# A first full Bass version of the one-layer ViT tower: patch embedding, masked attention with layer norms, and an expert-choice MoE with one-hot gather and scatter

A Trainium2 kernel in raw Bass, reviewed for correctness before it was run.

## The reference

~~~python
import numpy as np
import jax
import jax.numpy as jnp
def _softmax(x, axis=-1):
    return jax.nn.softmax(x, axis=axis)
def _gelu(x):
    return jax.nn.gelu(x, approximate=True)
def _silu(x):
    return jax.nn.silu(x)
def _sigmoid(x):
    return jax.nn.sigmoid(x)
def _layernorm(x, axis=-1, eps=1e-05):
    m = jnp.mean(x, axis=axis, keepdims=True)
    v = jnp.var(x, axis=axis, keepdims=True)
    return (x - m) / jnp.sqrt(v + eps)
def _scatter_add(tgt, idx, src, axis=0):
    return tgt.at[idx].add(src)
def _segment_sum(src, seg, n):
    return jax.ops.segment_sum(src, seg, n)
kernel_name = 'mk_vit_tower_cls_d1_tok_img512_r4_bdc53b'
def setup_inputs(seed: int=0):
    np.random.seed(seed)
    _w = jnp.asarray
    def _rec_inputs():
        import jax
        import jax.numpy as jnp
        _rk = jax.random.key(seed)
        x = -0.000356955 + 1 * jax.random.normal(jax.random.fold_in(_rk, 1), (16, 3, 96, 96), jnp.float32)
        cls_tok = 0.02 * jax.random.normal(jax.random.fold_in(_rk, 5), (1, 1, 128), jnp.float32)
        return (x, cls_tok)
    x, cls_tok = _rec_inputs()
    def _L0_tok_setup():
        import jax, jax.numpy as jnp
        import numpy as np
        key = jax.random.key(seed)
        k1, k2, k3 = jax.random.split(key, 3)
        B, C, H, W = (128, 3, 224, 224)
        E, p = (128, 16)
        K = C * p * p
        img = jax.random.normal(k1, (B, C, H, W), dtype=jnp.float32)
        w = jax.random.normal(k2, (E, K), dtype=jnp.float32) * (1.0 / np.sqrt(K))
        b = jax.random.normal(k3, (E,), dtype=jnp.float32)
        return {'img': img, 'w': w, 'b': b, 'patch_size': p}
    _L0_tok_all = _L0_tok_setup()
    _L0_tok_in = {k: v for k, v in _L0_tok_all.items() if k in ('w', 'b')}
    del _L0_tok_all
    def _L0_attn_setup():
        import jax, jax.numpy as jnp
        import numpy as np
        B, S, D = (8, 512, 128)
        HEADS = 8
        DEPTH = D // HEADS
        SCALE = DEPTH ** (-0.5)
        LN_EPS = 0.001
        key = jax.random.key(seed)
        ks = jax.random.split(key, 9)
        def w(k, shape, scale=0.02):
            return jax.random.normal(k, shape, dtype=jnp.float32) * scale
        return {'x': jax.random.normal(ks[0], (B, S, D), dtype=jnp.float32), 'Wq': w(ks[1], (D, D)), 'bq': jnp.zeros((D,), jnp.float32), 'Wk': w(ks[2], (D, D)), 'bk': jnp.zeros((D,), jnp.float32), 'Wv': w(ks[3], (D, D)), 'bv': jnp.zeros((D,), jnp.float32), 'Wo': w(ks[4], (D, D)), 'bo': jnp.zeros((D,), jnp.float32), 'gamma': jnp.ones((D,), jnp.float32), 'beta': jnp.zeros((D,), jnp.float32)}
    _L0_attn_all = _L0_attn_setup()
    _L0_attn_in = {k: v for k, v in _L0_attn_all.items() if k in ('Wq', 'bq', 'Wk', 'bk', 'Wv', 'bv', 'Wo', 'bo', 'gamma', 'beta')}
    del _L0_attn_all
    def _L0_ffn_setup():
        import jax, jax.numpy as jnp
        import numpy as np
        B, L, H, E, F, C = (8, 2048, 128, 8, 256, 2)
        key = jax.random.key(seed)
        ks = jax.random.split(key, 4)
        x = jax.random.normal(ks[0], (B, L, H), jnp.float32)
        Wg = jax.random.normal(ks[1], (H, E), jnp.float32) * H ** (-0.5)
        W1 = jax.random.normal(ks[2], (E, H, F), jnp.float32) * H ** (-0.5)
        b1 = jnp.zeros((E, F), jnp.float32)
        W2 = jax.random.normal(ks[3], (E, F, H), jnp.float32) * F ** (-0.5)
        b2 = jnp.zeros((E, H), jnp.float32)
        return {'x': x, 'Wg': Wg, 'W1': W1, 'b1': b1, 'W2': W2, 'b2': b2}
    _L0_ffn_all = _L0_ffn_setup()
    _L0_ffn_in = {k: v for k, v in _L0_ffn_all.items() if k in ('Wg', 'W1', 'b1', 'W2', 'b2')}
    del _L0_ffn_all
    return {'x': x, 'cls_tok': cls_tok, 'L0_tok_w': _L0_tok_in['w'], 'L0_tok_b': _L0_tok_in['b'], 'L0_attn_Wq': _L0_attn_in['Wq'], 'L0_attn_bq': _L0_attn_in['bq'], 'L0_attn_Wk': _L0_attn_in['Wk'], 'L0_attn_bk': _L0_attn_in['bk'], 'L0_attn_Wv': _L0_attn_in['Wv'], 'L0_attn_bv': _L0_attn_in['bv'], 'L0_attn_Wo': _L0_attn_in['Wo'], 'L0_attn_bo': _L0_attn_in['bo'], 'L0_attn_gamma': _L0_attn_in['gamma'], 'L0_attn_beta': _L0_attn_in['beta'], 'L0_ffn_Wg': _L0_ffn_in['Wg'], 'L0_ffn_W1': _L0_ffn_in['W1'], 'L0_ffn_b1': _L0_ffn_in['b1'], 'L0_ffn_W2': _L0_ffn_in['W2'], 'L0_ffn_b2': _L0_ffn_in['b2']}
def reference(x, cls_tok, L0_tok_w, L0_tok_b, L0_attn_Wq, L0_attn_bq, L0_attn_Wk, L0_attn_bk, L0_attn_Wv, L0_attn_bv, L0_attn_Wo, L0_attn_bo, L0_attn_gamma, L0_attn_beta, L0_ffn_Wg, L0_ffn_W1, L0_ffn_b1, L0_ffn_W2, L0_ffn_b2):
    import jax
    import jax.numpy as jnp
    def _L0_tok_ref(img, w, b, patch_size):
        import jax, jax.numpy as jnp
        import numpy as np
        B, C, H, W = img.shape
        p = patch_size
        Hp, Wp = (H // p, W // p)
        S = Hp * Wp
        patches = img.reshape(B, C, Hp, p, Wp, p)
        patches = patches.transpose(0, 2, 4, 1, 3, 5).reshape(B, S, C * p * p)
        out = jnp.einsum('bsk,ek->bse', patches, w) + b
        return out
    def _L0_attn_ref(x, Wq, bq, Wk, bk, Wv, bv, Wo, bo, gamma, beta):
        import jax, jax.numpy as jnp
        import numpy as np
        B, S, D = (8, 512, 128)
        HEADS = 8
        DEPTH = D // HEADS
        SCALE = DEPTH ** (-0.5)
        LN_EPS = 0.001
        q = jax.nn.relu(x @ Wq + bq) * SCALE
        k = jax.nn.relu(x @ Wk + bk)
        v = jax.nn.relu(x @ Wv + bv)
        scores = jnp.einsum('bsd,btd->bst', q, k)
        attn = jax.nn.softmax(scores, axis=-1)
        ctx = jnp.einsum('bst,btd->bsd', attn, v)
        out = jax.nn.relu(ctx @ Wo + bo)
        mu = jnp.mean(out, axis=-1, keepdims=True)
        var = jnp.var(out, axis=-1, keepdims=True)
        return (out - mu) * jax.lax.rsqrt(var + LN_EPS) * gamma + beta
    def _L0_ffn_ref(x, Wg, W1, b1, W2, b2):
        import jax, jax.numpy as jnp
        import numpy as np
        B, L, H, E, F, C = (8, 2048, 128, 8, 256, 2)
        b, l, h = x.shape
        e = Wg.shape[1]
        k = min(max(int(l * C / e), 1), l)
        S = jax.nn.softmax(x @ Wg, axis=-1)
        St = jnp.swapaxes(S, 1, 2)
        G, I = jax.lax.top_k(St, k)
        ex = jnp.take_along_axis(x[:, None], I[..., None], axis=2)
        hmid = jax.nn.gelu(jnp.einsum('bekh,ehf->bekf', ex, W1) + b1[None, :, None, :], approximate=False)
        out = jnp.einsum('bekf,efh->bekh', hmid, W2) + b2[None, :, None, :]
        vals = G[..., None] * out
        new_x = jnp.zeros_like(x).at[jnp.arange(b)[:, None, None], I].add(vals)
        return new_x
    h = _L0_tok_ref(x, L0_tok_w, L0_tok_b, 16)
    h = jnp.concatenate([jnp.broadcast_to(cls_tok, (h.shape[0], 1, h.shape[2])), h], axis=1)
    h = h + _L0_attn_ref(_layernorm(h, axis=-1), L0_attn_Wq, L0_attn_bq, L0_attn_Wk, L0_attn_bk, L0_attn_Wv, L0_attn_bv, L0_attn_Wo, L0_attn_bo, L0_attn_gamma, L0_attn_beta)
    h = h + _L0_ffn_ref(_layernorm(h, axis=-1), L0_ffn_Wg, L0_ffn_W1, L0_ffn_b1, L0_ffn_W2, L0_ffn_b2)
    return h
_drawn_inputs = setup_inputs
def setup_inputs(seed=0):
    import zlib
    import numpy as np
    out = dict(_drawn_inputs(seed))
    spreads = {'L0_attn_bq': (0.0, 0.8),
     'L0_attn_bk': (0.0, 0.8),
     'L0_attn_bv': (0.0, 0.1),
     'L0_attn_bo': (0.0, 0.1),
     'L0_attn_gamma': (1.0, 0.2),
     'L0_attn_beta': (0.0, 0.1),
     'L0_ffn_b1': (0.0, 0.527),
     'L0_ffn_b2': (0.0, 0.382)}
    factors = {'cls_tok': 6.506, 'L0_attn_Wq': 8.0, 'L0_attn_Wk': 8.0}
    for name, (base, spread) in spreads.items():
        noise = np.random.default_rng([zlib.crc32(name.encode()), seed]).standard_normal(out[name].shape)
        drawn = base * np.exp(spread * noise) if base else spread * noise
        out[name] = jnp.asarray(drawn.astype(out[name].dtype))
    for name, factor in factors.items():
        out[name] = (out[name] * factor).astype(out[name].dtype)
    return out
~~~

## The kernel

A first version; none has passed the check yet.

The kernel packs three 37-token images into each tile of 111 rows and pipelines six tiles through patch embedding, pre-norm, single-head attention with a block mask, post-norm and gating across all engines. Two groups of three tiles then run the MoE: the top nine tokens per expert are found with max8, a match-replace and one further maximum. A running count turns the choice into one-hot matrices that gather and scatter by matmul. Biases enter PSUM through bf16 selector matmuls over a three-part split that keeps fp32 precision, and every cross-engine dependency is a hand-written semaphore.

~~~python
import numpy as np
import concourse.bass as bass
from concourse import mybir
from contextlib import ExitStack
B, C, IMG, PATCH, D = 16, 3, 96, 16, 128
HP = IMG // PATCH
S = HP * HP + 1
KCH = C * PATCH * PATCH // 128
E, F = 8, 256
FCH = F // 128
TOPK = min(max(int(S * 2 / E), 1), S)
SCALE = 16 ** -0.5
EPS_PRE, EPS_ATTN = 1e-5, 1e-3
TILE_B = 3
TILES = -(-B // TILE_B)
NB = [min(TILE_B, B - TILE_B * t) for t in range(TILES)]
NT = [n * S for n in NB]
P = TILE_B * S
SL = TILE_B * TOPK
GROUP_T = 3
GROUPS = TILES // GROUP_T
NS = [sum(NB[GROUP_T * g:GROUP_T * (g + 1)]) * TOPK for g in range(GROUPS)]
EH = E // 2
BANK = 512
EC_PER_BANK = 6
EC_BANKS = -(-E * FCH // EC_PER_BANK)
MASK_OFF = -2.0 ** 100
I_TOK, I_CLS, I_Q, I_K, I_V, I_O, I_B1 = range(7)
I_B2 = I_B1 + E * FCH
ITEMS = I_B2 + E
C_ID, C_PART, C_IOTA, C_FEND = 0, 128, 131, 131 + SL
H_SEL, H_TOK, H_ML, H_MR, H_END = 0, ITEMS, ITEMS + P, ITEMS + 2 * P, ITEMS + 3 * P
def constants():
    cf = np.zeros((128, C_FEND), np.float32)
    cf[:, C_ID:C_ID + 128] = np.eye(128)
    for p in range(3 * ITEMS):
        cf[p, C_PART + p % 3] = SCALE if p // 3 == I_Q else 1.0
    cf[:, C_IOTA:C_IOTA + SL] = np.arange(1, SL + 1)
    ch = np.zeros((128, H_END), np.float32)
    for p in range(3 * ITEMS):
        ch[p, H_SEL + p // 3] = 1.0
    tok = np.arange(P)
    for s in range(3):
        ch[3 * I_TOK + s, H_TOK:H_TOK + P] = tok % S != 0
        ch[3 * I_CLS + s, H_TOK:H_TOK + P] = tok % S == 0
    for b in range(TILE_B):
        ch[b, H_ML:H_ML + P] = tok // S == b
        ch[b, H_MR:H_MR + P] = np.where(tok // S == b, 0.0, MASK_OFF)
    return cf, ch
def vit_block(nc, patches, w_tok, bias_rows, const_f, const_h, w_qkvo, w_gate, gamma, beta, w1, w2, out):
    f32, bf16 = mybir.dt.float32, mybir.dt.bfloat16
    ALU, ACT, AX = mybir.AluOpType, mybir.ActivationFunctionType, mybir.AxisListType
    ctx = ExitStack()
    with ctx:
        def sb(name, shape, dt=f32):
            return ctx.enter_context(nc.sbuf_tensor(name, shape, dt))
        def sem(name):
            return ctx.enter_context(nc.semaphore(name))
        xp = [sb(f"xp{t}", [128, KCH * NT[t]]) for t in range(TILES)]
        wt = sb("wt", [128, KCH * D])
        braw = sb("braw", [128, D])
        bhi, bmid = sb("bhi", [128, D], bf16), sb("bmid", [128, D], bf16)
        bres1, bres2 = sb("bres1", [128, D]), sb("bres2", [128, D])
        bsum1, bsum2 = sb("bsum1", [128, D]), sb("bsum2", [128, D])
        biases = sb("biases", [128, D], bf16)
        cf = sb("cf", [128, C_FEND])
        chf = sb("chf", [128, H_END])
        ch = sb("ch", [128, H_END], bf16)
        wqkvo = sb("wqkvo", [128, 4 * D])
        wqs = sb("wqs", [128, D])
        wg = sb("wg", [128, E])
        gam, bet = sb("gam", [P, D]), sb("bet", [P, D])
        w1s = sb("w1s", [128, E, F])
        w2s = sb("w2s", [128, E, FCH, D])
        stats = sb("stats", [P, TILES, 3, 6])
        mv = sb("mv", [P, TILES, 3, 2])
        vareps, rstd, power = sb("vareps", [P, TILES, 3]), sb("rstd", [P, TILES, 3]), sb("power", [P, 1])
        hn, hb, hnT = sb("hn", [P, TILES, D]), sb("hb", [P, TILES, D]), sb("hnT", [128, TILES, P])
        qk = sb("qk", [128, TILES, 2 * P])
        v = sb("v", [P, TILES, D])
        nmax, esum, erec = sb("nmax", [P, TILES]), sb("esum", [P, TILES]), sb("erec", [P, TILES])
        prob, attn = sb("prob", [P, TILES, P]), sb("attn", [P, TILES, P])
        attnT, ctxT = sb("attnT", [P, TILES, P]), sb("ctxT", [128, TILES, P])
        o, og, h1 = sb("o", [P, TILES, D]), sb("og", [P, TILES, D]), sb("h1", [P, TILES, D])
        xn, xnT = sb("xn", [P, TILES, D]), sb("xnT", [128, TILES, P])
        gnmax, gexp = sb("gnmax", [P, TILES]), sb("gexp", [P, TILES, E])
        gsum, grec = sb("gsum", [P, TILES]), sb("grec", [P, TILES])
        G = sb("G", [P, TILES, E])
        R = GROUP_T * E
        GT = [sb(f"GT{g}", [R, P]) for g in range(GROUPS)]
        top8 = [sb(f"top8_{g}", [R, TILE_B, 8]) for g in range(GROUPS)]
        ninth = [sb(f"ninth{g}", [R, TILE_B, 8]) for g in range(GROUPS)]
        left8 = [sb(f"left8_{g}", [R, P]) for g in range(GROUPS)]
        left9 = [sb(f"left9_{g}", [R, P]) for g in range(GROUPS)]
        chosen = [sb(f"chosen{g}", [R, P]) for g in range(GROUPS)]
        count = [sb(f"count{g}", [R, P]) for g in range(GROUPS)]
        slotT = [sb(f"slotT{g}", [R, P]) for g in range(GROUPS)]
        slot = [sb(f"slot{g}", [P, R]) for g in range(GROUPS)]
        pick = [sb(f"pick{g}", [P, R * SL]) for g in range(GROUPS)]
        wpick = [sb(f"wpick{g}", [P, R * SL]) for g in range(GROUPS)]
        exT = [sb(f"exT{g}", [128, E, NS[g]]) for g in range(GROUPS)]
        hid = [sb(f"hid{g}", [128, E * FCH, NS[g]]) for g in range(GROUPS)]
        yT = [sb(f"yT{g}", [128, R * SL]) for g in range(GROUPS)]
        y = [sb(f"y{g}", [EH * SL, GROUP_T * 2, D]) for g in range(GROUPS)]
        put = [sb(f"put{g}", [EH * SL, GROUP_T * 2, P]) for g in range(GROUPS)]
        res = sb("res", [P, TILES, D])
        warm = sb("warm", [1, 8])
        bank = [ctx.enter_context(nc.psum_tensor(f"bank{i}", [128, BANK], f32)) for i in range(8)]
        in_x = [sem(f"in_x{t}") for t in range(TILES)]
        in_wt, in_bias, in_cf, in_ch, in_qkvo, in_wg = (sem(n) for n in (
            "in_wt", "in_bias", "in_cf", "in_ch", "in_qkvo", "in_wg"))
        in_gb, in_w1, in_w2, out_done = sem("in_gb"), sem("in_w1"), sem("in_w2"), sem("out_done")
        dve_done = sem("dve_done")
        biases_ready, ch_ready, wqs_ready = sem("biases_ready"), sem("ch_ready"), sem("wqs_ready")
        fills_ready = sem("fills_ready")
        mv_ready = [sem(f"mv_ready{i}") for i in range(3)]
        vareps_ready = [sem(f"vareps_ready{i}") for i in range(3)]
        rstd_ready = [sem(f"rstd_ready{i}") for i in range(3)]
        power_ready = sem("power_ready")
        h_mm, hn_ready, h_used = sem("h_mm"), sem("hn_ready"), sem("h_used")
        hnT_mm, hnT_sb, qk_mm, qk_sb, v_mm, v_sb = (sem(n) for n in (
            "hnT_mm", "hnT_sb", "qk_mm", "qk_sb", "v_mm", "v_sb"))
        s_mm, nmax_ready, prob_ready, attn_ready = (sem(n) for n in ("s_mm", "nmax_ready", "prob_ready", "attn_ready"))
        attnT_mm, attnT_sb, ctx_mm, ctx_sb = (sem(n) for n in ("attnT_mm", "attnT_sb", "ctx_mm", "ctx_sb"))
        o_mm, o_sb, xn_ready, xnT_mm, xnT_sb = (sem(n) for n in ("o_mm", "o_sb", "xn_ready", "xnT_mm", "xnT_sb"))
        lg_mm, gnmax_ready, gexp_ready = sem("lg_mm"), sem("gnmax_ready"), sem("gexp_ready")
        G_ready, GT_mm, slotT_ready, slot_mm, pick_ready = (sem(n) for n in (
            "G_ready", "GT_mm", "slotT_ready", "slot_mm", "pick_ready"))
        wpick_ready, ex_mm, ex_sb = sem("wpick_ready"), sem("ex_mm"), sem("ex_sb")
        hid_mm, hid_sb, y_mm, yT_sb = sem("hid_mm"), sem("hid_sb"), sem("y_mm"), sem("yT_sb")
        yt_mm, y_sb, put_mm, put_sb = sem("yt_mm"), sem("y_sb"), sem("put_mm"), sem("put_sb")
        res_mm, res_ready = sem("res_mm"), sem("res_ready")
        ident = cf[:, C_ID:C_ID + 128]
        def sel(item, n):
            return ch[:, H_SEL + item:H_SEL + item + 1].broadcast_to([128, n])
        def sel_blocks(item, k, n):
            return ch[:, H_SEL + item:H_SEL + item + k].unsqueeze(2).broadcast_to([128, k, n])
        def group(t):
            return t // GROUP_T, t % GROUP_T
        def blocks(g):
            return [(i, GROUP_T * g + i) for i in range(GROUP_T)]
        def spans(g):
            full = sum(NB[GROUP_T * g + i] == TILE_B for i in range(GROUP_T))
            return [(0, full, SL)] + [(i, 1, NB[GROUP_T * g + i] * TOPK) for i in range(full, GROUP_T)]
        def slot_cols(buf, i, k, w):
            return buf[:, i * E * SL:i * E * SL + k * E * w].rearrange("p (r w) -> p r w", w=w)
        def half_cols(i, h, w):
            return slice(i * E * SL + h * EH * w, i * E * SL + (h + 1) * EH * w)
        def ec_blocks(n):
            return [(k, min(EC_PER_BANK, E * FCH - k)) for k in range(0, E * FCH, EC_PER_BANK)][n]
        block = ctx.enter_context(nc.Block())
        @block.sync
        def _(sp):
            sp.dma_start(braw[:, :], bias_rows).then_inc(in_bias, 16)
            sp.dma_start(wt[:, :], w_tok).then_inc(in_wt, 16)
            sp.dma_start(xp[0][:, :], patches[:, 0:KCH * NT[0]]).then_inc(in_x[0], 16)
            sp.dma_start(cf[:, :], const_f).then_inc(in_cf, 16)
            sp.dma_start(wqkvo[:, :], w_qkvo).then_inc(in_qkvo, 16)
            for t in range(1, TILES):
                at = KCH * sum(NT[:t])
                sp.dma_start(xp[t][:, :], patches[:, at:at + KCH * NT[t]]).then_inc(in_x[t], 16)
            sp.dma_start(w1s[:, :, :], w1).then_inc(in_w1, 16)
            sp.dma_start(w2s[:, :, :, :], w2).then_inc(in_w2, 16)
            for t in range(TILES):
                sp.wait_ge(res_ready, t + 1)
                at = sum(NT[:t])
                sp.dma_start(out[at:at + NT[t], :], res[0:NT[t], t, :]).then_inc(out_done, 16)
            sp.wait_ge(out_done, 16 * TILES)
        @block.gpsimd
        def _(pool):
            nc.gpsimd.memset(gexp[:, :, :], 0.0).then_inc(fills_ready, 1)
            nc.gpsimd.memset(gsum[:, :], 1.0).then_inc(fills_ready, 1)
            for g in range(GROUPS):
                nc.gpsimd.memset(ninth[g][:, :, :], -1.0).then_inc(fills_ready, 1)
            nc.gpsimd.memset(power[:, :], -0.5).then_inc(power_ready, 1)
            pool.wait_ge(power_ready, 1)
            def inv_std(t, which, eps):
                pool.wait_ge(mv_ready[which], t + 1)
                nc.gpsimd.tensor_scalar(vareps[0:NT[t], t, which:which + 1], mv[0:NT[t], t, which, 1:2],
                                        eps, None, ALU.add).then_inc(vareps_ready[which], 1)
                pool.wait_ge(vareps_ready[which], t + 1)
                nc.gpsimd.tensor_tensor(rstd[0:NT[t], t, which:which + 1], vareps[0:NT[t], t, which:which + 1],
                                        power[0:NT[t], :], ALU.pow).then_inc(rstd_ready[which], 1)
            for step in range(TILES + 2):
                if step < TILES:
                    inv_std(step, 0, EPS_PRE)
                if 0 <= step - 2 < TILES:
                    inv_std(step - 2, 1, EPS_ATTN)
                    inv_std(step - 2, 2, EPS_PRE)
            for g in range(GROUPS):
                pool.wait_ge(pick_ready, g + 1)
                for i, k, w in spans(g):
                    last = nc.gpsimd.tensor_tensor(
                        slot_cols(wpick[g], i, k, w), slot_cols(pick[g], i, k, w),
                        G[:, GROUP_T * g + i:GROUP_T * g + i + k, :].rearrange("p t e -> p (t e)").unsqueeze(2)
                        .broadcast_to([P, k * E, w]), ALU.mult)
                last.then_inc(wpick_ready, 1)
        @block.scalar
        def _(act):
            act.dma_start(chf[:, :], const_h).then_inc(in_ch, 16)
            act.dma_start(gam[:, :], gamma.partition_broadcast(P)).then_inc(in_gb, 16)
            act.dma_start(bet[:, :], beta.partition_broadcast(P)).then_inc(in_gb, 16)
            act.dma_start(wg[:, :], w_gate).then_inc(in_wg, 16)
            def hnT_copy(t):
                act.wait_ge(hnT_mm, t + 1)
                nc.scalar.activation(hnT[:, t, 0:NT[t]], bank[2][:, 0:NT[t]], ACT.Copy).then_inc(hnT_sb, 1)
            def v_relu(t):
                act.wait_ge(v_mm, t + 1)
                nc.scalar.activation(v[0:NT[t], t, :], bank[2][0:NT[t], 128:256], ACT.Relu).then_inc(v_sb, 1)
            def softmax_exp(t):
                act.wait_ge(nmax_ready, t + 1)
                nc.scalar.activation(prob[0:NT[t], t, 0:NT[t]], bank[4][0:NT[t], 0:NT[t]], ACT.Exp,
                                     bias=nmax[0:NT[t], t:t + 1],
                                     accum_out=esum[0:NT[t], t:t + 1]).then_inc(prob_ready, 1)
            def attnT_copy(t):
                act.wait_ge(attnT_mm, t + 1)
                nc.scalar.activation(attnT[0:NT[t], t, 0:NT[t]], bank[5][0:NT[t], 0:NT[t]],
                                     ACT.Copy).then_inc(attnT_sb, 1)
            def ctx_copy(t):
                act.wait_ge(ctx_mm, t + 1)
                nc.scalar.activation(ctxT[:, t, 0:NT[t]], bank[5][:, 128:128 + NT[t]], ACT.Copy).then_inc(ctx_sb, 1)
            def o_relu(t):
                act.wait_ge(o_mm, t + 1)
                nc.scalar.activation(o[0:NT[t], t, :], bank[6][0:NT[t], 0:D], ACT.Relu).then_inc(o_sb, 1)
            def xnT_copy(t):
                act.wait_ge(xnT_mm, t + 1)
                nc.scalar.activation(xnT[:, t, 0:NT[t]], bank[6][:, 128:128 + NT[t]], ACT.Copy).then_inc(xnT_sb, 1)
            def gate_exp(t):
                act.wait_ge(gnmax_ready, t + 1)
                if t == 0:
                    act.wait_ge(fills_ready, 2)
                nc.scalar.activation(gexp[0:NT[t], t, :], bank[7][0:NT[t], E * t:E * t + E], ACT.Exp,
                                     bias=gnmax[0:NT[t], t:t + 1],
                                     accum_out=gsum[0:NT[t], t:t + 1]).then_inc(gexp_ready, 1)
            for step in range(TILES + 2):
                if 0 <= step - 1 < TILES:
                    softmax_exp(step - 1)
                if 0 <= step - 2 < TILES:
                    o_relu(step - 2)
                if step < TILES:
                    hnT_copy(step)
                if 0 <= step - 1 < TILES:
                    attnT_copy(step - 1)
                if 0 <= step - 2 < TILES:
                    xnT_copy(step - 2)
                if step < TILES:
                    v_relu(step)
                if 0 <= step - 1 < TILES:
                    ctx_copy(step - 1)
                if 0 <= step - 2 < TILES:
                    gate_exp(step - 2)
            def ffn1_gelu(g):
                for n in range(EC_BANKS):
                    k0, k = ec_blocks(n)
                    act.wait_ge(hid_mm, EC_BANKS * g + n + 1)
                    nc.scalar.activation(hid[g][:, k0:k0 + k, :].rearrange("p k n -> p (k n)"),
                                         bank[3 + n][:, 0:k * NS[g]], ACT.Gelu).then_inc(hid_sb, 1)
            def put_copy(g):
                for n, (a, b) in enumerate(((0, 4), (4, 6))):
                    act.wait_ge(put_mm, 2 * g + n + 1)
                    for i in range(a, b):
                        t = GROUP_T * g + i // 2
                        last = nc.scalar.activation(
                            put[g][0:EH * NB[t] * TOPK, i, 0:NT[t]],
                            bank[3 + n][0:EH * NB[t] * TOPK, (i - a) * P:(i - a) * P + NT[t]], ACT.Copy)
                    last.then_inc(put_sb, 1)
            for g in range(GROUPS):
                ffn1_gelu(g)
                put_copy(g)
        @block.vector
        def _(dve):
            done = [0]
            def chain(ins):
                done[0] += 1
                ins.then_inc(dve_done, 1)
                dve.wait_ge(dve_done, done[0])
            def layernorm_stats(src, t, which):
                chain(nc.vector.bn_stats(stats[0:NT[t], t, which, :], src))
                nc.vector.bn_aggr(mv[0:NT[t], t, which, :], stats[0:NT[t], t, which, :]).then_inc(mv_ready[which], 1)
                dve.wait_ge(mv_ready[which], t + 1)
            def normalise(dst, src, t, which):
                return nc.vector.tensor_scalar(dst, src, mv[0:NT[t], t, which, 0:1],
                                               rstd[0:NT[t], t, which:which + 1], ALU.subtract, ALU.mult)
            dve.wait_ge(in_bias, 16)
            chain(nc.vector.tensor_copy(bhi[:, :], braw[:, :]))
            chain(nc.vector.tensor_tensor(bres1[:, :], braw[:, :], bhi[:, :], ALU.subtract))
            chain(nc.vector.tensor_copy(bmid[:, :], bres1[:, :]))
            chain(nc.vector.tensor_tensor(bres2[:, :], bres1[:, :], bmid[:, :], ALU.subtract))
            dve.wait_ge(in_ch, 16)
            nc.vector.tensor_copy(ch[:, :], chf[:, :]).then_inc(ch_ready, 1)
            dve.wait_ge(in_cf, 16)
            chain(nc.vector.tensor_scalar(bsum1[:, :], bhi[:, :], cf[:, C_PART:C_PART + 1], None, ALU.mult))
            chain(nc.vector.scalar_tensor_tensor(bsum2[:, :], bmid[:, :], cf[:, C_PART + 1:C_PART + 2],
                                                 bsum1[:, :], ALU.mult, ALU.add))
            nc.vector.scalar_tensor_tensor(biases[:, :], bres2[:, :], cf[:, C_PART + 2:C_PART + 3],
                                           bsum2[:, :], ALU.mult, ALU.add).then_inc(biases_ready, 1)
            dve.wait_ge(in_qkvo, 16)
            nc.vector.tensor_scalar(wqs[:, :], wqkvo[:, 0:D], SCALE, None, ALU.mult).then_inc(wqs_ready, 1)
            def pre_norm(t):
                dve.wait_ge(h_mm, t + 1)
                h = bank[t % 2][0:NT[t], 0:D]
                layernorm_stats(h, t, 0)
                dve.wait_ge(rstd_ready[0], t + 1)
                normalise(hn[0:NT[t], t, :], h, t, 0).then_inc(hn_ready, 1)
                if t == 0:
                    dve.wait_ge(in_gb, 32)
                nc.vector.tensor_tensor(hb[0:NT[t], t, :], h, bet[0:NT[t], :], ALU.add).then_inc(h_used, 1)
            def qk_relu(t):
                dve.wait_ge(qk_mm, t + 1)
                nc.vector.tensor_scalar(qk[:, t, 0:2 * NT[t]], bank[3][:, 0:2 * NT[t]], 0.0, None,
                                        ALU.max).then_inc(qk_sb, 1)
            def row_max(t):
                dve.wait_ge(s_mm, t + 1)
                nc.vector.tensor_reduce(nmax[0:NT[t], t:t + 1], bank[4][0:NT[t], 0:NT[t]], AX.X, ALU.max,
                                        negate=True).then_inc(nmax_ready, 1)
            def attn_norm(t):
                dve.wait_ge(prob_ready, t + 1)
                chain(nc.vector.reciprocal(erec[0:NT[t], t:t + 1], esum[0:NT[t], t:t + 1]))
                nc.vector.tensor_scalar(attn[0:NT[t], t, 0:NT[t]], prob[0:NT[t], t, 0:NT[t]],
                                        erec[0:NT[t], t:t + 1], None, ALU.mult).then_inc(attn_ready, 1)
            def post_norm(t):
                dve.wait_ge(o_sb, t + 1)
                layernorm_stats(o[0:NT[t], t, :], t, 1)
                chain(nc.vector.scalar_tensor_tensor(og[0:NT[t], t, :], o[0:NT[t], t, :], mv[0:NT[t], t, 1, 0:1],
                                                     gam[0:NT[t], :], ALU.subtract, ALU.mult))
                dve.wait_ge(h_used, t + 1)
                dve.wait_ge(rstd_ready[1], t + 1)
                chain(nc.vector.scalar_tensor_tensor(h1[0:NT[t], t, :], og[0:NT[t], t, :], rstd[0:NT[t], t, 1:2],
                                                     hb[0:NT[t], t, :], ALU.mult, ALU.add))
                layernorm_stats(h1[0:NT[t], t, :], t, 2)
                dve.wait_ge(rstd_ready[2], t + 1)
                normalise(xn[0:NT[t], t, :], h1[0:NT[t], t, :], t, 2).then_inc(xn_ready, 1)
            def gate_max(t):
                dve.wait_ge(lg_mm, t + 1)
                nc.vector.tensor_reduce(gnmax[0:NT[t], t:t + 1], bank[7][0:NT[t], E * t:E * t + E], AX.X, ALU.max,
                                        negate=True).then_inc(gnmax_ready, 1)
            for step in range(TILES + 2):
                if 0 <= step - 1 < TILES:
                    row_max(step - 1)
                if step < TILES:
                    pre_norm(step)
                if 0 <= step - 1 < TILES:
                    attn_norm(step - 1)
                if 0 <= step - 2 < TILES:
                    post_norm(step - 2)
                if step < TILES:
                    qk_relu(step)
                if 0 <= step - 2 < TILES:
                    gate_max(step - 2)
            def gate_probs(g):
                ts = slice(GROUP_T * g, GROUP_T * (g + 1))
                dve.wait_ge(gexp_ready, GROUP_T * (g + 1))
                chain(nc.vector.reciprocal(grec[:, ts], gsum[:, ts]))
                nc.vector.tensor_tensor(G[:, ts, :], gexp[:, ts, :],
                                        grec[:, ts].unsqueeze(2).broadcast_to([P, GROUP_T, E]),
                                        ALU.mult).then_inc(G_ready, 1)
            def top_k(g):
                dve.wait_ge(GT_mm, g + 1)
                chain(nc.vector.tensor_copy(GT[g][:, :], bank[0][0:R, 0:P]))
                for b in range(TILE_B):
                    last = nc.vector.max(top8[g][:, b, :], GT[g][:, b * S:(b + 1) * S])
                chain(last)
                for b in range(TILE_B):
                    last = nc.vector.match_replace(left8[g][:, b * S:(b + 1) * S], top8[g][:, b, :],
                                                   GT[g][:, b * S:(b + 1) * S], -1.0)
                chain(last)
                dve.wait_ge(fills_ready, 2 + GROUPS)
                chain(nc.vector.tensor_reduce(ninth[g][:, :, 0], left8[g][:, :].rearrange("r (b s) -> r b s", b=TILE_B),
                                              AX.X, ALU.max))
                for b in range(TILE_B):
                    last = nc.vector.match_replace(left9[g][:, b * S:(b + 1) * S], ninth[g][:, b, :],
                                                   left8[g][:, b * S:(b + 1) * S], -1.0)
                chain(last)
                chain(nc.vector.tensor_scalar(chosen[g][:, :], left9[g][:, :], 0.0, None, ALU.is_lt))
                chain(nc.vector.tensor_tensor_scan(count[g][:, :], chosen[g][:, :], chosen[g][:, :], 0.0,
                                                   ALU.add, ALU.max))
                nc.vector.tensor_tensor(slotT[g][:, :], count[g][:, :], chosen[g][:, :],
                                        ALU.mult).then_inc(slotT_ready, 1)
            def build_pick(g):
                dve.wait_ge(slot_mm, g + 1)
                chain(nc.vector.tensor_copy(slot[g][:, :], bank[0][0:P, 128:128 + R]))
                for i, k, w in spans(g):
                    last = nc.vector.tensor_tensor(
                        slot_cols(pick[g], i, k, w),
                        slot[g][:, E * i:E * (i + k)].unsqueeze(2).broadcast_to([P, k * E, w]),
                        cf[0:P, C_IOTA:C_IOTA + w].unsqueeze(1).broadcast_to([P, k * E, w]), ALU.is_equal)
                last.then_inc(pick_ready, 1)
            def ex_copy(g):
                dve.wait_ge(ex_mm, g + 1)
                for i, t in blocks(g):
                    n = NB[t] * TOPK
                    last = nc.vector.tensor_copy(
                        exT[g][:, :, i * SL:i * SL + n],
                        bank[1 + i // 2][:, (i % 2) * E * SL:(i % 2) * E * SL + E * n]
                        .rearrange("p (e n) -> p e n", e=E))
                last.then_inc(ex_sb, 1)
            def yT_copy(g):
                for h in range(2):
                    dve.wait_ge(y_mm, 2 * g + h + 1)
                    src = bank[6 + h][:, 0:EH * NS[g]].rearrange("p (e n) -> p e n", e=EH)
                    for i, k, w in spans(g):
                        for j in range(i, i + k):
                            last = nc.vector.tensor_copy(
                                yT[g][:, half_cols(j, h, w)].rearrange("p (e w) -> p e w", e=EH),
                                src[:, :, j * SL:j * SL + w])
                    last.then_inc(yT_sb, 1)
            def y_copy(g):
                for n, (a, b) in enumerate(((0, 4), (4, 6))):
                    dve.wait_ge(yt_mm, 2 * g + n + 1)
                    for i in range(a, b):
                        t = GROUP_T * g + i // 2
                        last = nc.vector.tensor_copy(y[g][0:EH * NB[t] * TOPK, i, :],
                                                     bank[1 + n][0:EH * NB[t] * TOPK, (i - a) * D:(i - a + 1) * D])
                    last.then_inc(y_sb, 1)
            def residual(g):
                for i, t in blocks(g):
                    dve.wait_ge(res_mm, t + 1)
                    nc.vector.tensor_tensor(res[0:NT[t], t, :], bank[0][0:NT[t], i * D:(i + 1) * D],
                                            h1[0:NT[t], t, :], ALU.add).then_inc(res_ready, 1)
            for g in range(GROUPS):
                gate_probs(g)
                top_k(g)
                build_pick(g)
                ex_copy(g)
                yT_copy(g)
                y_copy(g)
                residual(g)
        @block.tensor
        def _(pe):
            def embed(t, part):
                h = bank[t % 2][0:NT[t], 0:D]
                n = NT[t]
                if part == 0:
                    pe.wait_ge(in_x[t], 16)
                    if t == 0:
                        pe.wait_ge(in_wt, 16)
                    if t >= 2:
                        pe.wait_ge(h_used, t - 1)
                for c in range(2 * part, 2 * part + 2):
                    nc.tensor.matmul(h, xp[t][:, c * n:(c + 1) * n], wt[:, c * D:(c + 1) * D],
                                     start=(c == 0), stop=False)
                if part == 2:
                    if t == 0:
                        pe.wait_ge(ch_ready, 1)
                        pe.wait_ge(biases_ready, 1)
                    nc.tensor.matmul(h, ch[:, H_TOK:H_TOK + n], biases[:, :], start=False,
                                     stop=True).then_inc(h_mm, 1)
            def hn_transpose(t):
                pe.wait_ge(hn_ready, t + 1)
                if t == 0:
                    pe.wait_ge(in_cf, 16)
                if t >= 1:
                    pe.wait_ge(v_sb, t)
                nc.tensor.transpose(bank[2][:, 0:NT[t]], hn[0:NT[t], t, :], ident[0:NT[t], 0:NT[t]]).then_inc(hnT_mm, 1)
            def qkv(t):
                n = NT[t]
                pe.wait_ge(hnT_sb, t + 1)
                if t == 0:
                    pe.wait_ge(in_qkvo, 16)
                    pe.wait_ge(wqs_ready, 1)
                if t >= 1:
                    pe.wait_ge(qk_sb, t)
                nc.tensor.matmul(bank[3][:, 0:n], wqs[:, :], hnT[:, t, 0:n], start=True, stop=False)
                nc.tensor.matmul(bank[3][:, 0:n], biases[:, :], sel(I_Q, n), start=False, stop=True)
                nc.tensor.matmul(bank[3][:, n:2 * n], wqkvo[:, D:2 * D], hnT[:, t, 0:n], start=True, stop=False)
                nc.tensor.matmul(bank[3][:, n:2 * n], biases[:, :], sel(I_K, n), start=False,
                                 stop=True).then_inc(qk_mm, 1)
                nc.tensor.matmul(bank[2][0:n, 128:256], hnT[:, t, 0:n], wqkvo[:, 2 * D:3 * D], start=True, stop=False)
                nc.tensor.matmul(bank[2][0:n, 128:256], sel(I_V, n), biases[:, :], start=False,
                                 stop=True).then_inc(v_mm, 1)
            def scores(t):
                n = NT[t]
                pe.wait_ge(qk_sb, t + 1)
                if t >= 1:
                    pe.wait_ge(prob_ready, t)
                s = bank[4][0:n, 0:n]
                nc.tensor.matmul(s, ch[:, H_ML:H_ML + n], ch[:, H_MR:H_MR + n], start=True, stop=False)
                nc.tensor.matmul(s, qk[:, t, 0:n], qk[:, t, n:2 * n], start=False, stop=True).then_inc(s_mm, 1)
            def attn_transpose(t):
                n = NT[t]
                pe.wait_ge(attn_ready, t + 1)
                if t >= 1:
                    pe.wait_ge(ctx_sb, t)
                nc.tensor.transpose(bank[5][0:n, 0:n], attn[0:n, t, 0:n], ident[0:n, 0:n]).then_inc(attnT_mm, 1)
            def context(t):
                n = NT[t]
                pe.wait_ge(attnT_sb, t + 1)
                pe.wait_ge(v_sb, t + 1)
                nc.tensor.matmul(bank[5][:, 128:128 + n], v[0:n, t, :], attnT[0:n, t, 0:n], start=True,
                                 stop=True).then_inc(ctx_mm, 1)
            def project(t):
                n = NT[t]
                pe.wait_ge(ctx_sb, t + 1)
                if t >= 1:
                    pe.wait_ge(xnT_sb, t)
                nc.tensor.matmul(bank[6][0:n, 0:D], ctxT[:, t, 0:n], wqkvo[:, 3 * D:4 * D], start=True, stop=False)
                nc.tensor.matmul(bank[6][0:n, 0:D], sel(I_O, n), biases[:, :], start=False,
                                 stop=True).then_inc(o_mm, 1)
            def xn_transpose(t):
                pe.wait_ge(xn_ready, t + 1)
                nc.tensor.transpose(bank[6][:, 128:128 + NT[t]], xn[0:NT[t], t, :],
                                    ident[0:NT[t], 0:NT[t]]).then_inc(xnT_mm, 1)
            def gate(t):
                pe.wait_ge(xnT_sb, t + 1)
                if t == 0:
                    pe.wait_ge(in_wg, 16)
                if t >= 1:
                    pe.wait_ge(gexp_ready, t)
                nc.tensor.matmul(bank[7][0:NT[t], E * t:E * t + E], xnT[:, t, 0:NT[t]], wg[:, :], start=True,
                                 stop=True).then_inc(lg_mm, 1)
            for part in range(3):
                embed(0, part)
            for step in range(TILES + 2):
                now, prev, old, nxt = step, step - 1, step - 2, step + 1
                if now < TILES:
                    hn_transpose(now)
                if nxt < TILES:
                    embed(nxt, 0)
                if 0 <= prev < TILES:
                    attn_transpose(prev)
                if 0 <= old < TILES:
                    xn_transpose(old)
                if now < TILES:
                    qkv(now)
                if 0 <= prev < TILES:
                    context(prev)
                if nxt < TILES:
                    embed(nxt, 1)
                if 0 <= old < TILES:
                    gate(old)
                if now < TILES:
                    scores(now)
                if 0 <= prev < TILES:
                    project(prev)
                if nxt < TILES:
                    embed(nxt, 2)
            def gates_transpose(g):
                pe.wait_ge(G_ready, g + 1)
                nc.tensor.transpose(bank[0][0:R, 0:P], G[:, GROUP_T * g:GROUP_T * (g + 1), :]
                                    .rearrange("p t e -> p (t e)"), ident[0:P, 0:P]).then_inc(GT_mm, 1)
            def slots_transpose(g):
                pe.wait_ge(slotT_ready, g + 1)
                nc.tensor.transpose(bank[0][0:P, 128:128 + R], slotT[g][:, :], ident[0:R, 0:R]).then_inc(slot_mm, 1)
            def gather(g):
                pe.wait_ge(pick_ready, g + 1)
                for i, t in blocks(g):
                    n = NB[t] * TOPK
                    last = nc.tensor.matmul(bank[1 + i // 2][:, (i % 2) * E * SL:(i % 2) * E * SL + E * n],
                                            xn[0:NT[t], t, :], pick[g][0:NT[t], i * E * SL:i * E * SL + E * n],
                                            start=True, stop=True)
                last.then_inc(ex_mm, 1)
            def ffn1(g):
                n = NS[g]
                pe.wait_ge(ex_sb, g + 1)
                if g == 0:
                    pe.wait_ge(in_w1, 16)
                for k in range(EC_BANKS):
                    k0, kn = ec_blocks(k)
                    if g >= 1:
                        pe.wait_ge(put_sb, 2 * g)
                    nc.tensor.matmul(bank[3 + k][:, 0:kn * n], biases[:, :], sel_blocks(I_B1 + k0, kn, n),
                                     start=True, stop=False, skip_group_check=True)
                    for ec in range(k0, k0 + kn):
                        e, c = ec // FCH, ec % FCH
                        at = (ec - k0) * n
                        last = nc.tensor.matmul(bank[3 + k][:, at:at + n], w1s[:, e, c * 128:(c + 1) * 128],
                                                exT[g][:, e, :], start=False, stop=ec == k0 + kn - 1,
                                                skip_group_check=True)
                    last.then_inc(hid_mm, 1)
            def ffn2(g):
                n = NS[g]
                if g == 0:
                    pe.wait_ge(in_w2, 16)
                pe.wait_ge(hid_sb, EC_BANKS * (g + 1))
                for h in range(2):
                    nc.tensor.matmul(bank[6 + h][:, 0:EH * n], biases[:, :], sel_blocks(I_B2 + EH * h, EH, n),
                                     start=True, stop=False, skip_group_check=True)
                    for i in range(EH):
                        e = EH * h + i
                        for c in range(FCH):
                            last = nc.tensor.matmul(bank[6 + h][:, i * n:(i + 1) * n], w2s[:, e, c, :],
                                                    hid[g][:, FCH * e + c, :], start=False,
                                                    stop=(i == EH - 1 and c == FCH - 1), skip_group_check=True)
                    last.then_inc(y_mm, 1)
            def put_transpose(g):
                pe.wait_ge(wpick_ready, g + 1)
                pe.wait_ge(hid_sb, EC_BANKS * (g + 1))
                for k, (a, b) in enumerate(((0, 4), (4, 6))):
                    for i in range(a, b):
                        t, h = GROUP_T * g + i // 2, i % 2
                        n, w = NT[t], NB[t] * TOPK
                        last = nc.tensor.transpose(
                            bank[3 + k][0:EH * w, (i - a) * P:(i - a) * P + n],
                            wpick[g][0:n, half_cols(i // 2, h, w)], ident[0:n, 0:n])
                    last.then_inc(put_mm, 1)
            def y_transpose(g):
                pe.wait_ge(yT_sb, 2 * (g + 1))
                for k, (a, b) in enumerate(((0, 4), (4, 6))):
                    for i in range(a, b):
                        t, h = GROUP_T * g + i // 2, i % 2
                        w = NB[t] * TOPK
                        last = nc.tensor.transpose(bank[1 + k][0:EH * w, (i - a) * D:(i - a + 1) * D],
                                                   yT[g][:, half_cols(i // 2, h, w)], ident[:, :])
                    last.then_inc(yt_mm, 1)
            def combine(g):
                pe.wait_ge(y_sb, 2 * (g + 1))
                pe.wait_ge(put_sb, 2 * (g + 1))
                for i, t in blocks(g):
                    w = EH * NB[t] * TOPK
                    for h in range(2):
                        last = nc.tensor.matmul(bank[0][0:NT[t], i * D:(i + 1) * D], put[g][0:w, 2 * i + h, 0:NT[t]],
                                                y[g][0:w, 2 * i + h, :], start=h == 0, stop=h == 1)
                    if t % GROUP_T == GROUP_T - 1:
                        last.then_inc(res_mm, GROUP_T)
            for g in range(GROUPS):
                gates_transpose(g)
                slots_transpose(g)
                gather(g)
                ffn1(g)
                ffn2(g)
                put_transpose(g)
                y_transpose(g)
                combine(g)
def kernel(x, cls_tok, L0_tok_w, L0_tok_b, L0_attn_Wq, L0_attn_bq, L0_attn_Wk, L0_attn_bk, L0_attn_Wv, L0_attn_bv,
           L0_attn_Wo, L0_attn_bo, L0_attn_gamma, L0_attn_beta, L0_ffn_Wg, L0_ffn_W1, L0_ffn_b1, L0_ffn_W2, L0_ffn_b2):
    import concourse.bacc as bacc
    from concourse.bass_utils import run_bass_kernel_spmd
    px = np.asarray(x).reshape(B, C, HP, PATCH, HP, PATCH).transpose(1, 3, 5, 0, 2, 4).reshape(KCH, 128, B, S - 1)
    full = np.zeros((KCH, 128, B, S), np.float32)
    full[:, :, :, 1:] = px
    full = full.transpose(1, 0, 2, 3)
    patches = np.concatenate([full[:, :, TILE_B * t:TILE_B * t + NB[t]].reshape(128, KCH * NT[t])
                              for t in range(TILES)], axis=1)
    w_tok = np.asarray(L0_tok_w).reshape(D, KCH, 128).transpose(2, 1, 0).reshape(128, KCH * D)
    rows = np.concatenate([np.asarray(a).reshape(-1, D) for a in (
        L0_tok_b, cls_tok, L0_attn_bq, L0_attn_bk, L0_attn_bv, L0_attn_bo, L0_ffn_b1, L0_ffn_b2)])
    bias_rows = np.zeros((128, D), np.float32)
    bias_rows[0:3 * ITEMS] = np.repeat(rows, 3, axis=0)
    const_f, const_h = constants()
    w_qkvo = np.concatenate([np.asarray(a) for a in (L0_attn_Wq, L0_attn_Wk, L0_attn_Wv, L0_attn_Wo)], axis=1)
    arrays = {
        "patches": patches, "w_tok": w_tok, "bias_rows": bias_rows, "const_f": const_f, "const_h": const_h,
        "w_qkvo": w_qkvo, "w_gate": np.asarray(L0_ffn_Wg), "gamma": np.asarray(L0_attn_gamma),
        "beta": np.asarray(L0_attn_beta), "w1": np.asarray(L0_ffn_W1).transpose(1, 0, 2),
        "w2": np.asarray(L0_ffn_W2).reshape(E, FCH, 128, D).transpose(2, 0, 1, 3),
    }
    arrays = {name: np.ascontiguousarray(a) for name, a in arrays.items()}
    nc = bacc.Bacc("TRN2", target_bir_lowering=False, num_devices=1)
    args = [nc.dram_tensor(name, a.shape, mybir.dt.float32, kind="ExternalInput").ap() for name, a in arrays.items()]
    out = nc.dram_tensor("out", (B * S, D), mybir.dt.float32, kind="ExternalOutput").ap()
    vit_block(nc, *args, out)
    r = run_bass_kernel_spmd(nc, [arrays], core_ids=[0])
    return r.results[0]["out"].reshape(B, S, D)
~~~

## The check

The check is the build for the chip, then a run in the instruction-level simulator with its race detector on. The run must end, and the outputs must be finite and agree with the reference within bounds. The ways it can end:

A. it passes
B. a data race: two accesses to the same memory (SBUF, PSUM or DRAM) that nothing orders, a PSUM bank conflict among them
C. a semaphore race: a wait that different increments can meet, or an increment or clear that is not ordered with a wait and can change what the wait sees
D. deadlock or hang: instructions wait on each other for ever, whether the build finds the cycle, the simulator stops, or the run times out
E. NaN or inf turns up in an output or on the way
F. wrong values: finite, but they differ from the reference by more than the check allows
G. a read of memory that was never written or still holds another tile's data, or an access out of bounds
H. the build refuses the kernel: no space, an operand or instruction that the hardware rules do not allow, or a check of the builder such as low-precision accumulation
I. the chip stops the program with an error

## The review, before the run

**Sizes.** S=37, TOPK=9, NT=[111×5, 37], SL=27, NS=[81, 63]. The widest bank uses are 6·81=486, 4·111=444 and 4·128=512 fp32 columns, so all fit one bank. Eight banks fill PSUM exactly. SBUF is roughly 130 KB per partition, and about 75 semaphores are used.

**Front-end PSUM banks.**
- Banks 0/1: `embed` waits `h_used >= t-1`, which is the last DVE read of tile t-2.
- Bank 2: `hn_transpose` waits `v_sb >= t`; the V matmul follows `hnT_sb >= t+1`.
- Bank 3: `qkv` waits `qk_sb >= t`.
- Bank 4: `row_max`, then exp through `nmax_ready`; `scores` waits `prob_ready >= t`.
- Bank 5: `ctx_sb >= t` before the transpose, `attnT_sb` before `context`.
- Bank 6: `project` waits `xnT_sb >= t`; `xn_transpose` follows `xn_ready`, which follows `o_sb`.
- Bank 7: `gate` waits `gexp_ready >= t`.

**Hand-over to the MoE phase.** `gather(0)` writes bank 2 after `context(5)` waited `v_sb >= 6`. The doubtful case is bank 7. `G_ready` for group 0 needs only three exps, so it says nothing about `gate_exp(5)`. But `ffn2` waits `hid_sb >= 3`, and those GELUs follow `gate_exp(5)` in ACT's FIFO.

**Group reuse.**
- Banks 3/4: `put_sb >= 2*g` guards `ffn1(1)`.
- Bank 5: `hid_sb` was already waited in `ffn2(0)`.
- Bank 0: `G_ready` of group 1 follows `residual(0)` on DVE.
- Banks 1/2: `pick_ready` of group 1 follows `y_copy(0)`.
- Banks 6/7: `yT_sb >= 2` was waited in `y_transpose(0)`.

**Accumulation.** In `qkv` the second `start=True` comes after the first group is finished, so clearing written bits loses nothing. In `ffn1`/`ffn2` only the bias matmul starts. It covers every column later accumulated, which fits the bank-wide clear on the Trainium skill's PSUM page.

**Same-engine hazards.** DVE read-after-write goes through `chain`, or through a wait on `mv_ready` or `h_used`. Pool waits on `power_ready` and `vareps_ready`. Multi-instruction stages signal on the last one, which in-order engines permit.

**Deadlock.** In each step PE runs hnT, attnT, xnT, qkv, context, gate, scores, project. ACT and DVE consume in compatible orders, and Pool's `inv_std` order matches DVE's `pre_norm` then `post_norm`. No cycle is found.

**Counts.** `hid_mm` and `hid_sb` gain 3 per group; `put`, `y` and `yT` gain 2. `fills_ready` reaches 4 from one engine. `res_mm` rises by 3 once per group, so the waits at t+1 (1..3, 4..6) are all met only after every combine matmul, which also keeps DVE off bank 0 during PE writes.

**Uninitialised data.** Tile 5 has 37 rows. The `gexp`=0 and `gsum`=1 fills make G zero on the other rows, and ACT waits `fills_ready >= 2` before overwriting. The `put`, `y` and `pick` reads use the short widths (9, 36, 72) that were written. Bias rows past 90 are zeros.

**Top-k.** The unused `ninth` slots are -1 and match only entries that are already -1. The scan gives slots 1..27, nine per image. In the short tile, dummy rows get slots above 9 and are never selected.

**Numerics.** The mask -2^100 is exact in bf16 and its exp is 0. The bias split is about 24 bits. The Q scale commutes with ReLU. GELU is the exact form. A flip at the ninth/tenth boundary needs a gap near 1e-6, and only 128 boundaries exist.

**Least trust.** The builder's view of two forms deserves the least. One is `last.then_inc(res_mm, GROUP_T)`: the Trainium skill's overview says compute semaphores increment by 1, although the arithmetic is right. The other is the 3-D zero-step moving operand from `sel_blocks` against a 2-D output. Pool's `ALU.pow` is a smaller doubt. None is shown to be refused.

Chances: A 68%, B 6%, C 2%, D 2%, E 2%, F 6%, G 2%, H 11%, I 1%.

Forecast: A

## The result

The version passed the check.

## Why

The check ended in a pass, so no wait hung, the race detector was silent and the values agreed. The slips named below are reasoning from the code and were not run.

**Bank 7 hand-over.** `gate_exp(5)` on ScalarE reads bank 7, and group 0's `ffn2` later overwrites it. `G_ready` gives no cover there, because `gate_probs(0)` waits only `gexp_ready` at 3. The order comes from `pe.wait_ge(hid_sb, EC_BANKS * (g + 1))`. All three GELUs stand after `gate_exp(5)` in ScalarE's queue. Had `ffn2` waited only for `ex_sb`, PE could have written bank 7 under that read.

**Bank 0 in `combine`.** Three tiles share one bank, and `residual` reads it from VectorE. `if t % GROUP_T == GROUP_T - 1:` with `last.then_inc(res_mm, GROUP_T)` releases all three waits only after the last matmul. With one increment per tile, VectorE could read bank 0 while PE still wrote other columns. The Trainium skill's PSUM page treats that as a collision even for disjoint columns. With a single increment of 1, `residual(0)` would wait for 2 at its second tile. PE would go on to `gates_transpose(1)` and wait for a `G_ready` that VectorE issues only after `residual(0)`, which is a hang.

**Shared accumulation in `ffn1` and `ffn2`.** The bias matmul is the only one with `start=True` in each bank, and it covers all columns used later, 486 at most in `ffn1` and 324 in `ffn2`. Expert matmuls have `start=False` and add to it. A `start=True` on each expert's first matmul would have replaced the bias and given finite wrong numbers.

**Group reuse.** `ffn1(1)` waits `put_sb` at 2 before it writes banks 3 and 4. Bank 0 is safe for `gates_transpose(1)` because `gate_probs(1)` follows `residual(0)` on VectorE. Banks 1 and 2 are covered in the same way by `pick_ready`.

**Same-engine reads after writes.** The Trainium skill's VectorE page says the pipeline drain does not make these safe. `chain` attaches an increment and waits for it. After `bn_aggr` the code waits on `mv_ready` instead, and before `post_norm` reads `hb` it waits on `h_used`.

**The short tile.** Tile 5 has 37 rows, yet `gate_probs` and `top_k` work on all 111. The memsets of `gexp` to 0 and `gsum` to 1 give G = 0 on the rest. VectorE sees them through `act.wait_ge(fills_ready, 2)` followed by `gexp_ready`. Without the fills VectorE would read rows that nothing had written.

**Top nine.** The eight largest values are replaced by -1, then the ninth. The other seven entries of `ninth` are -1 and can match only values already replaced. The scan numbers the choices 1 to 27 over three images, nine each. The short tile compares only with 1 to 9, so its dummy rows match nothing.

**Mask.** `MASK_OFF` is finite and a power of two, so bf16 holds it exactly. The mask matmul multiplies it by zeros, and an infinity would have produced NaN there.

**Not settled.** The pass does not show how close the outputs came to the bounds, or how near the closest ninth-against-tenth choice was for these inputs. It also does not show which of the orderings above have slack, since no variant with a wait left out was run.

## On a chip

The gate probabilities rest on the Exp activation, which the Trainium skill's ScalarE page describes as a table approximation, measured up to 165 ULP off for inputs in [1, 2). Nothing shown tells whether the simulator's Exp matches it bit for bit, so a near-tie at the ninth expert slot could fall differently on a chip, and timing there is equally unshown.

## The review in hindsight

The review forecast A, and that is the result. The most useful step was following bank 7 from the front end into the expert phase. It noticed that `G_ready` "says nothing about `gate_exp(5)`" and then found the `hid_sb` wait that does order bank 7. It also read the increment of 3 on `res_mm` together with the waits, as both an arithmetic and a bank question.

The forms it trusted least were the increment of `GROUP_T`, the zero-step operand of `sel_blocks` and Pool's `ALU.pow`. All were accepted, and the review had rightly stopped short of calling them refused.

One estimate is thin. "A flip at the ninth/tenth boundary needs a gap near 1e-6" is stated without deriving the error of the exponentials. A measured Exp error of 165 ULP in fp32 is about 1e-5 to 2e-5 relative, so on a chip the risky gap could be wider. The pass does not test it, since the closest gap was not shown. The hand-over of banks 0, 1 and 3 to 6 from front end to expert phase was not spelled out, though the waits in the code do cover it.

## What to carry to other kernels

When a later phase takes over PSUM banks, find for each bank the last reader in the earlier phase and the exact wait that covers it, because a wait for a partial count may say nothing about the last tile. When several tiles share a bank, signal the reader only after the last write to the bank, or make each next write wait for the reader as `gate` does with `gexp_ready`, and check that the increment still meets every wait. When several accumulations are open at once in a bank, check that no later start flag clears the written bits of a sum still being added to, and that a shared bias matmul covers every column it must reach. When the last tile is short, trace every full-height operation to a fill of the unused rows.
